# A change to a kernel

A Trainium2 kernel in raw Bass. Each change is traced through the code before it is run; then its result is given, and at the end why.

## The inputs

From the reference program:

~~~python
kernel_name = 'mk_seq_preln_d1_jaxref_r4_d73c2d'
_drawn_inputs = setup_inputs
def setup_inputs(seed: int=0):
    np.random.seed(seed)
    _w = jnp.asarray
    def _L0_attn_setup():
        import jax, jax.numpy as jnp
        import numpy as np
        D_MODEL = 256
        NUM_HEADS = 16
        B, S = (1, 1024)
        key = jax.random.key(seed)
        kx, kq, kk, kv, ko = jax.random.split(key, 5)
        std = (1.0 / D_MODEL) ** 0.5
        def trunc(k):
            return std * jax.random.truncated_normal(k, -3.0, 3.0, (D_MODEL, D_MODEL), dtype=jnp.float32)
        return {'x': jax.random.normal(kx, (B, S, D_MODEL), dtype=jnp.float32), 'W_Q': trunc(kq), 'W_K': trunc(kk), 'W_V': trunc(kv), 'W_O': trunc(ko)}
    _L0_attn_in = _L0_attn_setup()
    def _L0_ffn_setup():
        import jax, jax.numpy as jnp
        import numpy as np
        HIDDEN = 256
        MOE_FF = 128
        SHARED_FF = 704
        NUM_EXPERTS = 16
        TOP_K = 2
        NORM_TOPK = True
        key = jax.random.key(seed)
        ks = jax.random.split(key, 8)
        s = 0.02
        return {'layer_input': jax.random.normal(ks[0], (1, 512, HIDDEN), dtype=jnp.float32), 'gate_w': jax.random.normal(ks[1], (NUM_EXPERTS, HIDDEN), dtype=jnp.float32) * s, 'w_gate_up': jax.random.normal(ks[2], (NUM_EXPERTS, HIDDEN, 2 * MOE_FF), dtype=jnp.float32) * s, 'w_down': jax.random.normal(ks[3], (NUM_EXPERTS, MOE_FF, HIDDEN), dtype=jnp.float32) * s, 'shared_w_gate': jax.random.normal(ks[4], (SHARED_FF, HIDDEN), dtype=jnp.float32) * s, 'shared_w_up': jax.random.normal(ks[5], (SHARED_FF, HIDDEN), dtype=jnp.float32) * s, 'shared_w_down': jax.random.normal(ks[6], (HIDDEN, SHARED_FF), dtype=jnp.float32) * s, 'shared_gate_w': jax.random.normal(ks[7], (1, HIDDEN), dtype=jnp.float32) * s}
    _L0_ffn_in = _L0_ffn_setup()
    _d = {'L0_attn_x': _L0_attn_in['x'], 'L0_attn_W_Q': _L0_attn_in['W_Q'], 'L0_attn_W_K': _L0_attn_in['W_K'], 'L0_attn_W_V': _L0_attn_in['W_V'], 'L0_attn_W_O': _L0_attn_in['W_O'], 'L0_ffn_gate_w': _L0_ffn_in['gate_w'], 'L0_ffn_w_gate_up': _L0_ffn_in['w_gate_up'], 'L0_ffn_w_down': _L0_ffn_in['w_down'], 'L0_ffn_shared_w_gate': _L0_ffn_in['shared_w_gate'], 'L0_ffn_shared_w_up': _L0_ffn_in['shared_w_up'], 'L0_ffn_shared_w_down': _L0_ffn_in['shared_w_down'], 'L0_ffn_shared_gate_w': _L0_ffn_in['shared_gate_w']}
    _x0 = _d['L0_attn_x']
    _d['L0_attn_x'] = jax.random.normal(jax.random.fold_in(jax.random.key(seed), 1), (8, 512, 256), dtype=_x0.dtype)
    del _x0
    return _d
def setup_inputs(seed=0):
    import zlib
    import numpy as np
    out = dict(_drawn_inputs(seed))
    spreads = {}
    factors = {'L0_ffn_gate_w': 7.261,
     'L0_ffn_w_gate_up': 6.734,
     'L0_ffn_w_down': 6.73,
     'L0_ffn_shared_w_gate': 4.117,
     'L0_ffn_shared_w_up': 4.06,
     'L0_ffn_shared_w_down': 4.078,
     'L0_ffn_shared_gate_w': 8.0}
    for name, (base, spread) in spreads.items():
        noise = np.random.default_rng([zlib.crc32(name.encode()), seed]).standard_normal(out[name].shape)
        drawn = base * np.exp(spread * noise) if base else spread * noise
        out[name] = jnp.asarray(drawn.astype(out[name].dtype))
    for name, factor in factors.items():
        out[name] = (out[name] * factor).astype(out[name].dtype)
    return out
~~~

## The kernel

This version passes the check below. Parts that the changes do not touch are left out, as marked.

~~~python
import concourse.bass as bass
from concourse import mybir
from contextlib import ExitStack
P = 128
B, S, D = 8, 512, 256
H, DH = 16, 16
DK = D // P
TB = S // P
NT = B * TB
HU = 8
GH = 4
UNITS = H // HU
GROUPS = HU // GH
STRIP = P // GH
E = 16
LOGITS = E + 1
EPS = 1e-5
NEG = -1.0e30
SCALE = float(DH) ** -0.5
ROW_HH, ROW_HL, ROW_LH = 0, DH, 2 * DH
ROWS_QK = 96
ROW_M = 96
ROWS_ALL = ROW_M + 1
BANK = 512
PAIRS = 5
PAIR = 2 * BANK
def block_of(head, kt):
    width = (TB - kt) * P
    if kt == 0:
        return head // 2, (head % 2) * BANK, width
    if kt == 1:
        return 2 + head // 2, (head % 2) * BANK, width
    if kt == 3:
        return 2 + head // 2, (head % 2) * BANK + 3 * P, width
    return 4, head * 2 * P, width
def max_jobs_of_group():
    return [(3, (h,)) for h in range(GH)] + [(2, (h,)) for h in range(GH)] + [(1, (0, 1)), (1, (2, 3)), (0, (0, 1, 2, 3))]
MAX_JOBS = max_jobs_of_group()
EVEN = [0, 2, 4, 6, 8, 11]
LATE = [0, 0, 0, 4, 8, 11]
WORK_BANKS = 3
def phase_steps(u, with_max, with_scores, split, between):
    steps = []
    for g in range(GROUPS):
        for p in range(PAIRS):
            if with_scores:
                steps.append(("S", (1 - u, g, p)))
            steps += between.get((g, p), [])
            if with_max:
                steps += [("max", (u, g, n)) for n in range(split[g][p], split[g][p + 1])]
    return steps
def steps_of(kind):
    before = kind in ("full", "eighth", "last")
    this = kind in ("first", "full", "eighth")
    after = kind in ("first", "full")
    project = [("xT", 0), ("xT", 1), ("Q", 0), ("K", 0)]
    if kind == "start":
        return [("moments_x", 0)] + project
    def only(condition, *steps):
        return list(steps) if condition else []
    steps = only(before, ("PV", 1))
    steps += phase_steps(0, this, before, (EVEN, EVEN), {(0, 1): only(before, ("oT", 1)), (1, 3): only(before, ("PV", 2))})
    steps += only(this, ("mT", 0), ("Q", 1), ("K", 1)) + only(before, ("oT", 2), ("PV", 3))
    steps += only(this, ("V", 0), ("V", 1)) + only(before, ("oT", 3)) + only(after, ("moments_x", 0))
    steps += phase_steps(1, this, this, (LATE, EVEN), {(0, 1): only(before, ("oTT", 0), ("oTT", 1)),
                                                       (0, 2): only(before, ("O", 0), ("O", 1), ("moments_x1", 0)),
                                                       (1, 3): only(this, ("PV", 0))})
    if after:
        steps += project
    steps += only(this, ("mT", 1), ("oT", 0))
    steps += only(before, ("x2T", 0), ("x2T", 1), ("L", 0), ("L", 1))
    return steps
EMPTIED_BY = {"xT": "dve", "Q": "dve", "K": "dve", "max": "dve", "mT": "act", "V": "act", "oT": "dve", "oTT": "dve",
              "O": "dve", "x2T": "act", "L": "dve"}
SPLIT_STEPS = ("xT", "Q", "K", "oTT")
class Work:
    def __init__(self, it, kind):
        self.steps, self.kind = steps_of(kind), kind
        self.banked = [x for x in self.steps if x[0] in EMPTIED_BY]
        self.it = it
    @staticmethod
    def amount(steps, what):
        if what == "ready":
            return sum(k in EMPTIED_BY for k, _ in steps)
        if what == "hi":
            return sum(k in SPLIT_STEPS for k, _ in steps)
        if what == "chain":
            return sum({"moments_x": TB, "moments_x1": TB, "oT": 1}.get(k, 0) for k, _ in steps)
        if what == "ticks":
            return sum(k in ("moments_x", "moments_x1") for k, _ in steps)
        return sum(EMPTIED_BY.get(k) == what for k, _ in steps)
    def base(self, what):
        if self.kind == "start":
            return 0
        base = self.amount(steps_of("start"), what)
        if self.kind == "first":
            return base
        full, eighth = (self.amount(steps_of(k), what) for k in ("full", "eighth"))
        base += self.amount(steps_of("first"), what)
        if self.kind == "last":
            return base + (B - 2) * full + eighth
        return (self.it - 1) * full + base
    def before(self, what, kind, which):
        return self.base(what) + self.amount(self.steps[:self.steps.index((kind, which))], what)
    def upto(self, what, kind, which):
        return self.base(what) + self.amount(self.steps[:self.steps.index((kind, which)) + 1], what)
    def bank(self, kind, which):
        first = {"start": (), "first": ("start",)}.get(self.kind, ("start", "first"))
        return (sum(self.amount(steps_of(k), "ready") for k in first) + self.banked.index((kind, which))) % WORK_BANKS
    def freed(self, kind, which):
        return EMPTIED_BY[kind], self.upto(EMPTIED_BY[kind], kind, which)
    def needed(self, kind, which):
        n = self.banked.index((kind, which)) - WORK_BANKS
        if n >= 0:
            return [self.freed(*self.banked[n])]
        return [] if self.kind == "start" else [(e, self.base(e)) for e in ("act", "dve")]
assert Work.amount(steps_of("full"), "ready") % WORK_BANKS == 0
def is_number(value, *which):
    return isinstance(value, int) and value in which
class Chain:
    def __init__(self, engine, sem, base=0):
        self.engine, self.sem, self.base, self.n = engine, sem, base, 0
    def step(self, instruction):
        instruction.then_inc(self.sem, 1)
        self.n += 1
    def wait(self):
        self.engine.wait_ge(self.sem, self.base + self.n)
class Ticks(Chain):
    def __init__(self, engine, sem, tiny):
        super().__init__(engine, sem)
        self.tiny = tiny
    def start(self, base):
        self.base, self.n = base, 0
    def tick(self):
        self.wait()
        self.step(self.tiny())
def exact_product(pe, out, stationary, moving, start, stop):
    (s_hi, s_lo), (m_hi, m_lo) = stationary, moving
    pe.matmul(out, s_hi, m_hi, start=start, stop=False)
    pe.matmul(out, s_hi, m_lo, start=False, stop=False)
    return pe.matmul(out, s_lo, m_hi, start=False, stop=stop)
def build_attention(nc, ctx, x, wq, wk, wv, wo, gates, logits_all, qk_dram, x1_dram, xn2_dram, xg_dram):
    f32, f32r, bf16 = mybir.dt.float32, mybir.dt.float32r, mybir.dt.bfloat16
    ALU, ACT, AX = mybir.AluOpType, mybir.ActivationFunctionType, mybir.AxisListType
    def sb(name, shape, dt):
        return ctx.enter_context(nc.sbuf_tensor(name, shape, dt))
    def ps(name, shape):
        return ctx.enter_context(nc.psum_tensor(name, shape, f32))
    def sem(name):
        return ctx.enter_context(nc.semaphore(name))
    wstage = sb("wstage", [P, 4, DK, D], f32)
    w_hi = sb("w_hi", [P, 4, DK, D], f32r)
    w_lo = sb("w_lo", [P, 4, DK, D], f32r)
    gates_sb = sb("gates_sb", [P, DK, LOGITS], f32)
    ident = sb("ident", [P, P], f32)
    ident16 = sb("ident16", [P, P], bf16)
    mask16 = sb("mask16", [P, P], bf16)
    minus_half = sb("minus_half", [P, TB], f32)
    zeros = sb("zeros", [P, 4, D], f32)
    xb = sb("xb", [P, TB, D], f32)
    xn = sb("xn", [P, TB, D], f32)
    xT_hi = sb("xT_hi", [P, DK, S], f32r)
    xT_lo = sb("xT_lo", [P, DK, S], f32r)
    qk_sb = sb("qk_sb", [P, 2, 2, S], f32r)
    q_st = [sb(f"q_st{u}", [P, HU, S], f32r) for u in range(UNITS)]
    k_st = [sb(f"k_st{u}", [P, HU, S], f32r) for u in range(UNITS)]
    v_aug = sb("v_aug", [P, TB, H, STRIP], f32)
    probs = sb("probs", [P, GROUPS, PAIRS * PAIR], f32)
    neg_max = [sb(f"neg_max{u}", [P, TB, HU], f32) for u in range(UNITS)]
    max_row = [sb(f"max_row{u}", [HU, S], f32r) for u in range(UNITS)]
    o_raw = sb("o_raw", [P, 2, S], f32)
    inverse = sb("inverse", [P, TB, GH], f32)
    o_tok = sb("o_tok", [P, TB, D], f32)
    oT_hi, oT_lo = sb("oT_hi", [P, DK, S], f32r), sb("oT_lo", [P, DK, S], f32r)
    xres = sb("xres", [P, TB, D], f32)
    x1 = sb("x1", [P, TB, D], f32)
    xn2 = sb("xn2", [P, TB, D], f32)
    x2T = sb("x2T", [P, DK, S], f32)
    stats = [sb(f"stats{n}", [P, TB, 6], f32) for n in range(2)]
    mean_var = [sb(f"mean_var{n}", [P, TB, 2], f32) for n in range(2)]
    rstd = [sb(f"rstd{n}", [P, TB], f32) for n in range(2)]
    pool_scratch, dve_scratch = sb("pool_scratch", [1, 3], f32), sb("dve_scratch", [1, 1], f32)
    ps_s = ps("ps_s", [P, 2, PAIR])
    ps_o = ps("ps_o", [P, S])
    ps_w = ps("ps_w", [P, WORK_BANKS, BANK])
    weights_in, gates_in = sem("weights_in"), sem("gates_in")
    stack_made = [sem(f"stack_made{u}") for u in range(UNITS)]
    zeros_made, weights_split = sem("zeros_made"), sem("weights_split")
    zero_rows_out = sem("zero_rows_out")
    x_in, xres_in = sem("x_in"), sem("xres_in")
    moments_done = [sem(f"moments_done{n}") for n in range(2)]
    xn_done, xn2_done = sem("xn_done"), sem("xn2_done")
    work_ready = sem("work_ready")
    freed = {"act": sem("freed_by_act"), "dve": sem("freed_by_dve")}
    hi_done = sem("hi_done")
    stack_out = sem("stack_out")
    stack_in = [sem(f"stack_in{u}") for u in range(UNITS)]
    max_row_in = [sem(f"max_row_in{u}") for u in range(UNITS)]
    scores_ready, exp_done, mask_done = sem("scores_ready"), sem("exp_done"), sem("mask_done")
    pv_done, o_copied = sem("pv_done"), sem("o_copied")
    x1_out, xn2_out = sem("x1_out"), sem("xn2_out")
    dve_chain, pool_chain, dve_ticks, pool_ticks = (sem(n) for n in ("dve_chain", "pool_chain", "dve_ticks", "pool_ticks"))
    x_v = x.rearrange("b (t p) d -> b p t d", p=P)
    x1_v = x1_dram.rearrange("(b t p) d -> b p t d", b=B, p=P)
    xn2_v = xn2_dram.rearrange("(b t p) d -> b p t d", b=B, p=P)
    STACK_READS = 6
    def batch(view, b):
        if isinstance(b, int):
            return view[b]
        return view[bass.ds(b, 1)].rearrange("o p t d -> (o p) t d")
    def iterations(engine, body):
        body(0, "first")
        with engine.Fori(1, B - 1) as it:
            body(it, "full")
        body(B - 1, "eighth")
        body(B, "last")
    def has(kind):
        return kind in ("full", "eighth", "last"), kind != "last", kind in ("first", "full")
    def group_of(it, slot):
        return 4 * it + (slot - 4 if slot else 0)
    POOL_CONSTS = 8
    block = ctx.enter_context(nc.Block())
    @block.sync
    def _(sp):
        sp.dma_start(xb[:, :, :], batch(x_v, 0)).then_inc(x_in, 16)
        for n, w in enumerate((wq, wk, wv, wo)):
            sp.dma_start(wstage[:, n], w).then_inc(weights_in, 16)
        sp.dma_start(gates_sb[:, :, :], gates).then_inc(gates_in, 16)
        def stack(w, it, u):
            q = it * UNITS + u
            start = is_number(it, 0)
            sp.wait_ge(freed["dve"], w.freed("K", u)[1])
            for op in range(2):
                sp.dma_start(qk_dram[u, op], qk_sb[:, op].bitcast(f32)).then_inc(stack_out, 16)
            if not start:
                sp.wait_ge(scores_ready, GROUPS * PAIRS * (q - 1))
            else:
                sp.wait_ge(stack_made[u], 3)
            sp.wait_ge(stack_out, 32 * (q + 1))
            for op, (dst, parts) in enumerate(((q_st[u], (0, 0, 1)), (k_st[u], (0, 1, 0)))):
                for n, part in enumerate(parts):
                    src = qk_dram[u, op].rearrange("(j d) r t -> r d j t", d=DH)[part]
                    sp.dma_start(dst[n * DH:(n + 1) * DH].bitcast(f32), src).then_inc(stack_in[u], 16)
        def max_rows(w, it, u):
            sp.wait_ge(freed["act"], w.freed("mT", u)[1])
            sp.dma_start(q_st[u][ROW_M:ROW_M + 1].bitcast(f32).rearrange("o j t -> o (j t)"), max_row[u][:, :].bitcast(f32)).then_inc(max_row_in[u], 16)
        def body(it, kind):
            w = Work(it, kind)
            before, this, after = has(kind)
            if after:
                sp.wait_ge(xn_done, it + 1)
                sp.dma_start(xb[:, :, :], batch(x_v, it + 1)).then_inc(x_in, 16)
            if before:
                sp.wait_ge(x1_out, 16 * it)
                sp.dma_start(xres[:, :, :], batch(x_v, it - 1)).then_inc(xres_in, 16)
            if this:
                max_rows(w, it, 0)
                stack(w, it, 1)
            if kind == "first":
                sp.wait_ge(zeros_made, 1)
                for n in range(MOE_TILES // 4):
                    sp.dma_start(xg_dram[n * 4:(n + 1) * 4].rearrange("t p d -> p t d"), zeros[:, :, :]).then_inc(zero_rows_out, 16)
            if before:
                sp.wait_ge(freed["dve"], w.freed("O", 1)[1])
                sp.dma_start(batch(x1_v, it - 1), x1[:, :, :]).then_inc(x1_out, 16)
                sp.wait_ge(xn2_done, it)
                sp.dma_start(batch(xn2_v, it - 1), xn2[:, :, :]).then_inc(xn2_out, 16)
            if after:
                stack(w, it + 1, 0)
            if this:
                max_rows(w, it, 1)
        stack(Work(0, "start"), 0, 0)
        iterations(sp, body)
        sp.wait_ge(x1_out, 16 * (B + 1))
        sp.wait_ge(xn2_out, 16 * (B + 1))
        sp.wait_ge(zero_rows_out, 16 * (MOE_TILES // 4))
    @block.gpsimd
    def _(pool):
        first = Chain(pool, pool_chain)
        first.step(pool.memset(ident[:, :], 0.0))
        first.step(pool.memset(ident16[:, :], 0.0))
        first.step(pool.memset(mask16[:, :], 0.0))
        first.step(pool.memset(minus_half[:, :], -0.5))
        first.step(pool.memset(v_aug[:, :, :, DH:STRIP], 1.0))
        pool.memset(zeros[:, :, :], 0.0).then_inc(zeros_made, 1)
        pool.memset(pool_scratch[:, 0:1], 0.0).then_inc(x1_out, 16)
        pool.memset(pool_scratch[:, 1:2], 0.0).then_inc(xn2_out, 16)
        first.wait()
        for m in (ident, ident16):
            first.step(pool.affine_select(out=m[:, :], in_=m[:, :], compare_op=ALU.not_equal, fill=1.0, base=0,
                                          pattern=[[-1, P]], channel_multiplier=1))
        first.step(pool.affine_select(out=mask16[:, :], in_=mask16[:, :], compare_op=ALU.is_ge, fill=NEG, base=0,
                                      pattern=[[-1, P]], channel_multiplier=1))
        pool.memset(q_st[0][:, :, :].bitcast(f32), 0.0).then_inc(stack_made[0], 1)
        tiny = first.n
        assert tiny == POOL_CONSTS
        ticks = Ticks(pool, pool_ticks, lambda: pool.tensor_tensor(out=pool_scratch[:, 2:3], in0=minus_half[0:1, 0:1],
                                                                   in1=minus_half[0:1, 0:1], op=ALU.add))
        def layer_norm(n, source, target, base):
            chain = Chain(pool, pool_chain, base)
            mv = mean_var[n]
            chain.step(pool.tensor_scalar(out=rstd[n][:, :], in0=mv[:, :, 1], scalar1=EPS, scalar2=None, op0=ALU.add))
            chain.wait()
            chain.step(pool.tensor_tensor(out=rstd[n][:, :], in0=rstd[n][:, :], in1=minus_half[:, :], op=ALU.pow))
            chain.wait()
            ticks.tick()
            for t in range(TB):
                last = pool.tensor_scalar(out=target[:, t, :], in0=source[:, t, :], scalar1=mv[:, t, 0:1],
                                          scalar2=rstd[n][:, t:t + 1], op0=ALU.subtract, op1=ALU.mult)
            return chain, last
        def masks(q, g):
            for p in range(PAIRS):
                pool.wait_ge(exp_done, PAIRS * (GROUPS * q + g) + p + 1)
                ticks.tick()
                v = probs[:, g, p * PAIR:(p + 1) * PAIR]
                for first_col, step, number in [[(0, BANK, 2)], [(0, BANK, 2), (3 * P, BANK, 2)], [(0, 2 * P, 4)]][(p >= 2) + (p >= 4)]:
                    diagonal = v.rearrange("p (k n) -> p k n", n=step)[:, :, first_col:first_col + P]
                    last = pool.affine_select(out=diagonal, in_=diagonal, compare_op=ALU.is_ge, fill=0.0, base=0,
                                              pattern=[[0, number], [1, P]], channel_multiplier=-1)
                last.then_inc(mask_done, 1)
        LN_STEPS = 2
        def norm_x(it, steps):
            pool.wait_ge(moments_done[0], it + 1)
            ticks.tick()
            _, last = layer_norm(0, xb, xn, steps)
            last.then_inc(xn_done, 1)
        norm_x(0, tiny)
        pool.memset(q_st[1][:, :, :].bitcast(f32), 0.0).then_inc(stack_made[1], 1)
        pool.memset(k_st[1][0:ROW_M].bitcast(f32), 0.0).then_inc(stack_made[1], 1)
        def body(it, kind):
            w = Work(it, kind)
            base = tiny + LN_STEPS if kind == "first" else tiny + 2 * LN_STEPS + (it - 1) * 2 * LN_STEPS
            LN_TICKS, MASK_TICKS = 2, GROUPS * PAIRS
            in_full = 2 * LN_TICKS + UNITS * MASK_TICKS
            ticks.start(LN_TICKS if kind == "first" else (it - 1) * in_full + (2 * LN_TICKS + MASK_TICKS))
            if kind == "last":
                base = base - LN_STEPS
                ticks.base -= LN_TICKS
            before, this, after = has(kind)
            if before:
                for g in range(GROUPS):
                    masks(2 * it - 1, g)
            if after:
                pool.wait_ge(work_ready, w.base("ready"))
                norm_x(it + 1, base)
                base = base + LN_STEPS
            if this:
                masks(2 * it, 0)
            if before:
                pool.wait_ge(moments_done[1], it)
                pool.wait_ge(xn2_out, 16 * it)
                pool.wait_ge(work_ready, w.base("ready"))
                ticks.tick()
                _, last = layer_norm(1, x1, xn2, base)
                last.then_inc(xn2_done, 1)
            if this:
                masks(2 * it, 1)
        iterations(pool, body)
    @block.scalar
    def _(act):
        def step(w, it, kind, which):
            if kind in EMPTIED_BY and kind not in ("max", "oT", "O", "L"):
                act.wait_ge(work_ready, w.upto("ready", kind, which))
                bank = ps_w[:, w.bank(kind, which), :]
            if kind == "xT":
                act.activation(xT_hi[:, which, :], bank, ACT.Copy).then_inc(hi_done, 1)
            elif kind == "Q":
                q = (it + 1) * UNITS if which == 0 and w.kind != "start" else it * UNITS + which
                if not is_number(q, 0):
                    act.wait_ge(stack_out, 32 * q)
                act.activation(qk_sb[:, 0, 0, :], bank, ACT.Copy, scale=SCALE).then_inc(hi_done, 1)
            elif kind == "K":
                act.activation(qk_sb[:, 1, 0, :], bank, ACT.Copy).then_inc(hi_done, 1)
            elif kind == "oTT":
                act.activation(oT_hi[:, which, :], bank, ACT.Copy).then_inc(hi_done, 1)
            elif kind == "mT":
                if w.kind != "first":
                    act.wait_ge(max_row_in[which], 16 * it)
                act.activation(max_row[which][:, :], bank[0:HU, :], ACT.Copy).then_inc(freed["act"], 1)
            elif kind == "V":
                act.activation(v_aug[:, 2 * which:2 * which + 2, :, 0:DH], bank.rearrange("p (t h d) -> p t h d", t=2, h=H), ACT.Copy)\
                   .then_inc(freed["act"], 1)
            elif kind == "x2T":
                act.activation(x2T[:, which, :], bank, ACT.Copy).then_inc(freed["act"], 1)
            elif kind == "S":
                u, g, p = which
                G = GROUPS * (2 * it - u) + g
                if p == 0 and not is_number(G, 0, 1):
                    act.wait_ge(pv_done, G - 1)
                act.wait_ge(scores_ready, PAIRS * G + p + 1)
                act.activation(probs[:, g, p * PAIR:(p + 1) * PAIR], ps_s[:, (PAIRS * g + p) % 2, :], ACT.Exp).then_inc(exp_done, 1)
            elif kind == "PV":
                G = group_of(it, which)
                act.wait_ge(pv_done, G + 1)
                if w.kind != "first":
                    act.wait_ge(work_ready, w.base("ready") if which in (1, 2) else w.upto("ready", "oT", {3: 1, 0: 2}[which]))
                act.activation(o_raw[:, which % 2, :], ps_o[:, :], ACT.Copy).then_inc(o_copied, 1)
        def body(it, kind):
            w = Work(it, kind)
            for name, which in w.steps:
                step(w, it, name, which)
        body(0, "start")
        iterations(act, body)
    @block.vector
    def _(dve):
        at_start = Chain(dve, dve_chain)
        dve.wait_ge(weights_in, 64)
        at_start.step(dve.tensor_copy(w_hi[:, :, :, :], wstage[:, :, :, :]))
        at_start.wait()
        dve.tensor_tensor(out=w_lo[:, :, :, :], in0=wstage[:, :, :, :], in1=w_hi[:, :, :, :].bitcast(f32), op=ALU.subtract)\
           .then_inc(weights_split, 1)
        at_start = at_start.n
        ticks = Ticks(dve, dve_ticks, lambda: dve.memset(dve_scratch[:, :], 0.0))
        def moments(n, source, base):
            chain = Chain(dve, dve_chain, base)
            for t in range(TB):
                chain.step(dve.bn_stats(out=stats[n][:, t, :], in_=source[:, t, :]))
            chain.wait()
            ticks.tick()
            for t in range(TB):
                last = dve.bn_aggr(out=mean_var[n][:, t, :], in_=stats[n][:, t, :])
            last.then_inc(moments_done[n], 1)
            return chain.n
        def lower(w, kind, which, hi_part, lo_part, scale=1.0):
            dve.wait_ge(hi_done, w.upto("hi", kind, which))
            dve.scalar_tensor_tensor(out=lo_part, in0=ps_w[:, w.bank(kind, which), :], scalar=scale,
                                     in1=hi_part.bitcast(f32), op0=ALU.mult, op1=ALU.subtract).then_inc(freed["dve"], 1)
        def step(w, it, kind, which):
            if kind in ("max", "oT", "O", "L"):
                dve.wait_ge(work_ready, w.upto("ready", kind, which))
                bank = ps_w[:, w.bank(kind, which), :]
            if kind == "xT":
                lower(w, kind, which, xT_hi[:, which, :], xT_lo[:, which, :])
            elif kind == "Q":
                lower(w, kind, which, qk_sb[:, 0, 0, :], qk_sb[:, 0, 1, :], SCALE)
            elif kind == "K":
                lower(w, kind, which, qk_sb[:, 1, 0, :], qk_sb[:, 1, 1, :])
            elif kind == "oTT":
                lower(w, kind, which, oT_hi[:, which, :], oT_lo[:, which, :])
            elif kind == "max":
                u, g, n = which
                qt, heads = MAX_JOBS[n]
                width, h = (qt + 1) * P, g * GH + heads[0]
                dve.tensor_reduce(out=neg_max[u][:, qt, h:h + len(heads)],
                                  in_=bank[:, 0:len(heads) * width].rearrange("p (h n) -> p h n", h=len(heads)),
                                  axis=AX.X, op=ALU.max, negate=True).then_inc(freed["dve"], 1)
            elif kind == "oT":
                dve.wait_ge(freed["dve"], w.before("dve", kind, which))
                v = bank.rearrange("p (t h c) -> p t h c", t=TB, h=GH)
                chain = Chain(dve, dve_chain, w.before("chain", kind, which) + at_start)
                chain.step(dve.reciprocal(inverse[:, :, :], v[:, :, :, DH]))
                chain.wait()
                head = {0: 0, 1: GH, 2: HU, 3: HU + GH}[which]
                dve.tensor_tensor(out=o_tok[:, :, head * DH:(head + GH) * DH].rearrange("p t (h d) -> p t h d", h=GH), in0=v[:, :, :, 0:DH],
                                  in1=inverse[:, :, :].unsqueeze(3).to_broadcast([P, TB, GH, DH]), op=ALU.mult).then_inc(freed["dve"], 1)
            elif kind == "O":
                if which == 0:
# ... lines 458 to 474 left out
        def body(it, kind):
            w = Work(it, kind)
            for name, which in w.steps:
                step(w, it, name, which)
        start = Work(0, "start")
        step(start, 0, "moments_x", 0)
        dve.memset(k_st[0][0:ROW_M].bitcast(f32), 0.0).then_inc(stack_made[0], 1)
        dve.memset(k_st[0][ROW_M:P].bitcast(f32), 1.0).then_inc(stack_made[0], 1)
        for name, which in start.steps[1:]:
            step(start, 0, name, which)
        dve.memset(k_st[1][ROW_M:P].bitcast(f32), 1.0).then_inc(stack_made[1], 1)
        iterations(dve, body)
    @block.tensor
    def _(pe):
        def bank_for(w, kind, which):
            for e, count in w.needed(kind, which):
                pe.wait_ge(freed[e], count)
            return ps_w[:, w.bank(kind, which), :]
        def transposed(w, kind, k, source):
            out = bank_for(w, kind, k)
            for t in range(TB):
                last = pe.transpose(out[:, t * P:(t + 1) * P], source[:, t, k * P:(k + 1) * P], ident[:, :])
            last.then_inc(work_ready, 1)
        def project_qk(w, kind, u):
            out, n, cols = bank_for(w, kind, u), ("Q", "K").index(kind), slice(u * P, (u + 1) * P)
            for k in range(DK):
                last = exact_product(pe, out, (w_hi[:, n, k, cols], w_lo[:, n, k, cols]), (xT_hi[:, k, :], xT_lo[:, k, :]),
                                     start=k == 0, stop=k == DK - 1)
            last.then_inc(work_ready, 1)
        def project_tokens(w, kind, which, parts, n):
            out = bank_for(w, kind, which)
            for t in (2 * which, 2 * which + 1):
                for k in range(DK):
                    last = exact_product(pe, out[:, (t % 2) * D:(t % 2 + 1) * D], tuple(v[:, k, t * P:(t + 1) * P] for v in parts),
                                         (w_hi[:, n, k, :], w_lo[:, n, k, :]), start=k == 0, stop=k == DK - 1)
            last.then_inc(work_ready, 1)
        def max_job(w, it, u, g, n):
# ... lines 512 to 514 left out
            if g == 0 and n == 0:
                pe.wait_ge(stack_in[u], STACK_READS * 16 * (it + 1))
            for i, hh in enumerate(heads):
                h = g * GH + hh
                pe.matmul(out[:, i * width:(i + 1) * width], q_st[u][0:ROWS_QK, h, qt * P:(qt + 1) * P], k_st[u][0:ROWS_QK, h, 0:width],
                          start=i == 0, stop=False)
            blocks = out[:, 0:len(heads) * width].rearrange("p (h n) -> p h n", h=len(heads))[:, :, width - P:width]
            last = pe.matmul(blocks, ident16[:, :], mask16[:, :].unsqueeze(1).to_broadcast([P, len(heads), P]), start=False, stop=True)
            last.then_inc(work_ready, 1)
        def score_pair(it, q, u, g, p):
            n = PAIRS * (GROUPS * q + g) + p
            if g == 0 and p == 0:
                pe.wait_ge(max_row_in[u], 16 * (it + 1 - u))
            if not is_number(n, 0, 1):
                pe.wait_ge(exp_done, n - 1)
            for hh in range(GH):
                for kt in range(TB):
                    pair, col, width = block_of(hh, kt)
                    if pair == p:
                        h = g * GH + hh
                        last = pe.matmul(ps_s[:, (PAIRS * g + p) % 2, col:col + width], k_st[u][0:ROWS_ALL, h, kt * P:(kt + 1) * P],
                                         q_st[u][0:ROWS_ALL, h, kt * P:S], start=True, stop=True)
            last.then_inc(scores_ready, 1)
        def p_v(q, u, g):
            G = GROUPS * q + g
            pe.wait_ge(mask_done, PAIRS * (G + 1))
            if not is_number(G, 0):
                pe.wait_ge(o_copied, G)
            for kt in range(TB):
                for hh in range(GH):
                    pair, col, width = block_of(hh, kt)
                    last = pe.matmul(ps_o[hh * STRIP:(hh + 1) * STRIP, kt * P:S], v_aug[:, kt, u * HU + g * GH + hh, :],
                                     probs[:, g, pair * PAIR + col:pair * PAIR + col + width], start=kt == 0, stop=kt == TB - 1)
            last.then_inc(pv_done, 1)
        def max_rows(w, u):
            out = bank_for(w, "mT", u)
            pe.wait_ge(freed["dve"], w.freed("max", (u, GROUPS - 1, len(MAX_JOBS) - 1))[1])
            for t in range(TB):
                last = pe.transpose(out[0:HU, t * P:(t + 1) * P], neg_max[u][:, t, :], ident[:, :])
            last.then_inc(work_ready, 1)
        def step(w, it, kind, which):
# ... lines 556 to 577 left out
            elif kind == "oT":
                G = group_of(it, which)
# ... lines 580 to 605 left out
        def body(it, kind):
            w = Work(it, kind)
            for name, which in w.steps:
                step(w, it, name, which)
# ... lines 610 to 614 left out
FF = 704
FT = (FF + P - 1) // P
FF_LAST = FF - (FT - 1) * P
F = 128
EW = DK * 2 * F + D
MOE_TILES = (2 * B * S + E * (P - 1)) // P
MOE_TILES += -MOE_TILES % 4
TILE_PAIRS = MOE_TILES // 2
X_BANK, UP_BANK, H_BANK, Y_BANK = 0, 2, 4, 6
SLOTS = MOE_TILES * P
HALF = B // 2
def build_routing(nc, ctx, logits_all, slots, tile_expert, weight, gate, shared_up, shared_down, stage, up_parts, down_parts):
    f32, bf16, i32, u32 = mybir.dt.float32, mybir.dt.bfloat16, mybir.dt.int32, mybir.dt.uint32
    ALU, ACT, AX = mybir.AluOpType, mybir.ActivationFunctionType, mybir.AxisListType
    def sb(name, shape, dt=f32):
        return ctx.enter_context(nc.sbuf_tensor(name, shape, dt))
    def sem(name):
        return ctx.enter_context(nc.semaphore(name))
    iota_e, iota_t = sb("iota_e", [P, E]), sb("iota_t", [P, MOE_TILES])
    before, ones = sb("before", [P, P], bf16), sb("ones", [P, P], bf16)
# ... lines 635 to 645 left out
    ps_rank = ctx.enter_context(nc.psum_tensor("ps_rank", [P, NT, E], f32))
    ps_count = ctx.enter_context(nc.psum_tensor("ps_count", [P, NT, E], f32))
# ... lines 648 to 652 left out
    chunks = []
    for src, (hi, lo) in ((shared_up, up_parts), (shared_down, down_parts)):
        width = FF if src is shared_up else EW
        for first in range(0, src.shape[1], width):
            cols = slice(first, first + width)
            chunks.append((src[:, cols], hi[:, cols], lo[:, cols]))
    block = ctx.enter_context(nc.Block())
    @block.sync
    def _(sp):
        for n, (src, _, _) in enumerate(chunks):
            if n >= 2:
                sp.wait_ge(lo_done, n - 1)
            sp.dma_start(stage[:, n % 2, 0:src.shape[1]], src).then_inc(stage_in[n % 2], 16)
    @block.gpsimd
    def _(pool):
        pool.iota(iota_e[:, :], pattern=[[1, E]], base=0, channel_multiplier=0, allow_small_or_imprecise_dtypes=True).then_inc(consts_done, 1)
        pool.iota(iota_t[:, :], pattern=[[1, MOE_TILES]], base=0, channel_multiplier=0, allow_small_or_imprecise_dtypes=True).then_inc(consts_done, 1)
        pool.memset(one_col[:, :], 1.0).then_inc(consts_done, 1)
        pool.memset(ones[:, :], 1.0).then_inc(consts_done, 1)
        pool.memset(before[:, :], 1.0).then_inc(consts_raw, 1)
        pool.wait_ge(consts_raw, 1)
        pool.affine_select(out=before[:, :], in_=before[:, :], compare_op=ALU.is_gt, fill=0.0, base=0,
                           pattern=[[1, P]], channel_multiplier=-1).then_inc(consts_done, 1)
        for n, (_, hi, lo) in enumerate(chunks):
            pool.wait_ge(hi_done, n + 1)
            pool.tensor_tensor(out=lo, in0=stage[:, n % 2, 0:hi.shape[1]], in1=hi.bitcast(f32), op=ALU.subtract).then_inc(lo_done, 1)
    @block.scalar
    def _(act):
        for n, (_, hi, _) in enumerate(chunks):
            if n == 2:
                act.wait_ge(args_ready, 2)
                act.activation(exps[:, :, :], args[:, :, :], ACT.Exp).then_inc(exps_ready, 1)
            act.wait_ge(stage_in[n % 2], 16 * (n // 2 + 1))
            act.activation(hi, stage[:, n % 2, 0:hi.shape[1]], ACT.Copy).then_inc(hi_done, 1)
    @block.tensor
    def _(pe):
        pe.wait_ge(consts_done, 5)
        pe.wait_ge(choices_ready, 1)
        flat = both[:, :, :].rearrange("p t e -> p (t e)")
        pe.matmul(ps_rank[:, :, :].rearrange("p t e -> p (t e)"), before[:, :], flat, start=True, stop=True)
        pe.matmul(ps_count[:, :, :].rearrange("p t e -> p (t e)"), ones[:, :], flat, start=True, stop=True).then_inc(counts_ready, 1)
# ... lines 694 to 696 left out
        def do(instruction):
            chain.step(instruction)
            chain.wait()
# ... lines 700 to 742 left out
def build_ffn(nc, ctx, slots, tile_expert, weight, gate, x1_dram, xn2_dram, xg_dram, yg_dram, y1_dram,
              stage, up_parts, down_parts, experts, out):
    f32, f32r = mybir.dt.float32, mybir.dt.float32r
    ALU, ACT = mybir.AluOpType, mybir.ActivationFunctionType
    def sb(name, shape, dt=f32):
        return ctx.enter_context(nc.sbuf_tensor(name, shape, dt))
    def sem(name):
        return ctx.enter_context(nc.semaphore(name))
# ... lines 751 to 765 left out
    ps = ctx.enter_context(nc.psum_tensor("ps_f", [P, 8, BANK], f32))
# ... lines 767 to 784 left out
    SCATTERS = 2 * TB * 16
    def item(view, n):
        return view[n] if isinstance(n, int) else view[bass.ds(n, 1)].squeeze(0)
    PER = E // HALF
    assert PER % 2 == 0 and PER == TB
    def two_halves(engine, ahead, first_half, between, second_half):
        for start, half in ((0, first_half), (HALF, second_half)):
            if start:
                between()
            ahead(start)
            half(start, True)
            with engine.Fori(start + 1, start + HALF - 1) as b:
                half(b, True)
            half(start + HALF - 1, False)
    def pairs_loop(engine, two_pairs):
        two_pairs(0, True)
        with engine.Fori(2, TILE_PAIRS - 3, 2) as q:
            two_pairs(q, True)
        two_pairs(TILE_PAIRS - 2, False)
    def expert(e, part, lo, hi):
        return ex[:, e, part, lo:hi] if isinstance(e, int) else ex[:, bass.ds(e, 1), part, lo:hi].rearrange("p o n -> p (o n)")
    def width(j):
        return P if j < FT - 1 else FF_LAST
    block = ctx.enter_context(nc.Block())
    @block.sync
    def _(sp):
        def load_xn(b):
            sp.dma_start(xn[:, :, :], item(xn2_v, b)).then_inc(xn_in, 16)
        def load_x1(b):
            sp.wait_ge(x1_left, 16 * b)
            sp.dma_start(x1[:, :, :], item(x1_v, b)).then_inc(x1_in, 16)
        def load_next_xn(b, more):
            if more:
                sp.wait_ge(xT_ready, DK * (b + 1))
                load_xn(b + 1)
        def first_half(b, more):
# ... lines 821 to 825 left out
            for i in range(PER):
                e = b * PER + i
                if not is_number(e, 0, 1):
                    sp.wait_ge(w_split, e - 1)
                sp.dma_start(stage[:, i % 2, :], item(experts, e)).then_inc(stage_in[i % 2], 16)
            sp.wait_ge(y_done, TB * (b + 1))
            sp.dma_start(item(y1_v, b), x1[:, :, :]).then_inc(x1_left, 16)
        def load_pair(q, par):
            if not is_number(q, 0, 1):
                sp.wait_ge(m_xT, q - 1)
            sp.dma_start(xg[:, par], item(xg_pairs, q)).then_inc(moe_in[par], 16)
        def two_pairs(q, more):
            if more:
                load_pair(q + 2, 0)
                load_pair(q + 3, 1)
        def tiles():
            for par in range(2):
                sp.wait_ge(scattered[par], SCATTERS * HALF)
                load_pair(par, par)
            pairs_loop(sp, two_pairs)
            sp.wait_ge(m_xT, TILE_PAIRS)
            load_xn(HALF)
            for par in range(2):
                sp.wait_ge(moe_out[par], 8 * TILE_PAIRS)
            load_y1(0)
        def load_y1(b):
            sp.dma_start(y1[:, :, :], item(y1_v, b)).then_inc(y1_in, 16)
        def second_half(b, more):
            load_x1(b)
            load_next_xn(b, more)
            sp.wait_ge(both_added, 2 * TB * (b - HALF) + TB)
            sp.dma_start(item(out_v, b - HALF), y1[:, :, :]).then_inc(result_out, 16)
            if more:
                sp.wait_ge(result_out, 16 * (b - HALF + 1))
                load_y1(b - HALF + 1)
            sp.wait_ge(both_added, 2 * TB * (b - HALF + 1))
            sp.dma_start(item(out_v, b), x1[:, :, :]).then_inc(x1_left, 16)
# ... lines 863 to 892 left out
    def _(act):
        def split_xT(b):
            for k in range(DK):
                act.wait_ge(xT_ready, b * DK + (k + 1))
                act.activation(xT_hi[:, k, :], ps[:, k, :], ACT.Copy).then_inc(xT_hi_done, 1)
# ... lines 898 to 913 left out
        def first_half(b, more):
            def split_expert(i):
                e = b * PER + i
                act.wait_ge(stage_in[i % 2], 8 * (e - i % 2) + 16)
                act.activation(expert(e, 0, 0, EW), stage[:, i % 2, :], ACT.Copy).then_inc(w_hi_done, 1)
            shared(b, more, split_expert)
        def split_x(q, par):
            act.wait_ge(m_xT, q + 1)
            act.activation(xgT_hi[:, par, :], ps[:, X_BANK + par, :], ACT.Copy).then_inc(m_xT_hi, 1)
        def two_pairs(q, more):
            for par in range(2):
                act.wait_ge(m_up, q + par + 1)
                if not is_number(q, 0):
                    act.wait_ge(m_h, q + par - 1)
                act.activation(silu_e[:, par], ps[:, UP_BANK + par, :].rearrange("p (t f) -> p t f", t=2)[:, :, 0:F], ACT.Silu)\
# ... lines 929 to 934 left out
            for par in range(2):
                act.wait_ge(m_down, q + par + 1)
                if not is_number(q, 0):
                    act.wait_ge(moe_out[par], 8 * q)
                act.activation(y_e[:, par], ps[:, Y_BANK + par, :].rearrange("p (t d) -> p t d", t=2), ACT.Copy).then_inc(m_y, 1)
                act.wait_ge(m_y, q + par + 1)
                act.dma_start(item(yg_pairs, q + par), y_e[:, par]).then_inc(moe_out[par], 16)
        def tiles():
            act.wait_ge(x1_left, 16 * HALF)
            for par in range(2):
                split_x(par, par)
            pairs_loop(act, two_pairs)
        two_halves(act, split_xT, first_half, tiles, shared)
    @block.vector
    def _(dve):
        def split_xT(b):
            for k in range(DK):
                dve.wait_ge(xT_hi_done, b * DK + (k + 1))
                dve.tensor_tensor(out=xT_lo[:, k, :], in0=ps[:, k, :], in1=xT_hi[:, k, :].bitcast(f32), op=ALU.subtract).then_inc(xT_split, 1)
# ... lines 954 to 975 left out
        def add_rows(c, t, n, buffer, done):
            dve.scalar_tensor_tensor(out=buffer[:, t, :], in0=back[:, t, c, :], scalar=weight[:, c, bass.ds(n, 1)],
                                     in1=buffer[:, t, :], op0=ALU.mult, op1=ALU.add).then_inc(done, 1)
        def add_first(m, t, n, buffer):
            dve.wait_ge(gathered[t], (m - t) * 8 + 32)
            add_rows(0, t, n, buffer, first_added)
        def add_second(m, t, n, buffer):
            dve.wait_ge(first_added, m + 1)
            add_rows(1, t, n, buffer, both_added)
        def first_half(b, more):
            def split_expert(i):
                e = b * PER + i
                dve.wait_ge(w_hi_done, e + 1)
                dve.tensor_tensor(out=expert(e, 1, 0, EW), in0=stage[:, i % 2, :], in1=expert(e, 0, 0, EW).bitcast(f32),
                                  op=ALU.subtract).then_inc(w_split, 1)
            shared(b, more, split_expert)
        def split_x(q, par):
            dve.wait_ge(m_xT_hi, q + 1)
            dve.tensor_tensor(out=xgT_lo[:, par, :], in0=ps[:, X_BANK + par, :], in1=xgT_hi[:, par, :].bitcast(f32), op=ALU.subtract)\
               .then_inc(m_xT_split, 1)
        def two_pairs(q, more):
            for par in range(2):
                dve.wait_ge(m_silu, q + par + 1)
                if not is_number(q, 0):
                    dve.wait_ge(m_hT, q + par - 1)
                dve.tensor_tensor(out=h_e[:, par], in0=ps[:, UP_BANK + par, :].rearrange("p (t f) -> p t f", t=2)[:, :, F:2 * F],
# ... lines 1002 to 1008 left out
        def tiles():
            for par in range(2):
                split_x(par, par)
            pairs_loop(dve, two_pairs)
        def second_half(b, more):
            old = b - HALF
            def add_old(t):
                if t == 0:
                    dve.wait_ge(y1_in, 16 * (old + 1))
                add_first(old * 2 * TB + t, t, old * TB + t, y1)
                add_second(old * 2 * TB + t, t, old * TB + t, y1)
# ... lines 1020 to 1028 left out
    def _(pe):
        def transpose_xn(b):
            pe.wait_ge(xn_in, 16 * (b + 1))
            pe.wait_ge(xT_split, b * DK)
            for k in range(DK):
                for t in range(TB):
                    last = pe.transpose(ps[:, k, t * P:(t + 1) * P], xn[:, t, k * P:(k + 1) * P], ident[:, :])
                last.then_inc(xT_ready, 1)
# ... lines 1037 to 1059 left out
        def experts_of(q):
            return [pe.value_load(tile_expert[0:1, bass.ds(q * 2 + t, 1)], min_val=0, max_val=E - 1) for t in range(2)]
        def transpose_x(q, par):
            pe.wait_ge(moe_in[par], 8 * (q - par) + 16)
            if not is_number(q, 0, 1):
                pe.wait_ge(m_xT_split, q - 1)
            for n in range(2 * DK):
                t, k = divmod(n, DK)
                last = pe.transpose(ps[:, X_BANK + par, n * P:(n + 1) * P], xg[:, par, t, k * P:(k + 1) * P], ident[:, :])
            last.then_inc(m_xT, 1)
        def gate_and_up(q, par, chosen):
            pe.wait_ge(m_xT_split, q + 1)
            if not is_number(q, 0, 1):
                pe.wait_ge(m_h, q - 1)
            for n in range(2 * DK):
                t, k = divmod(n, DK)
                last = exact_product(pe, ps[:, UP_BANK + par, t * 2 * F:(t + 1) * 2 * F],
                                     tuple(v[:, par, n * P:(n + 1) * P] for v in (xgT_hi, xgT_lo)),
                                     tuple(expert(chosen[t], part, k * 2 * F, (k + 1) * 2 * F) for part in range(2)),
                                     start=k == 0, stop=k == DK - 1)
            last.then_inc(m_up, 1)
        def transpose_h(q, par):
            pe.wait_ge(m_h, q + 1)
            if not is_number(q, 0, 1):
                pe.wait_ge(m_hT_split, q - 1)
            for t in range(2):
                last = pe.transpose(ps[:, H_BANK + par, t * P:(t + 1) * P], h_e[:, par, t, :], ident[:, :])
            last.then_inc(m_hT, 1)
        def project_down(q, par, chosen):
            pe.wait_ge(m_hT_split, q + 1)
            if not is_number(q, 0, 1):
                pe.wait_ge(m_y, q - 1)
            for t in range(2):
                last = exact_product(pe, ps[:, Y_BANK + par, t * D:(t + 1) * D], tuple(v[:, par, t * P:(t + 1) * P] for v in (hT_hi, hT_lo)),
                                     tuple(expert(chosen[t], part, DK * 2 * F, EW) for part in range(2)), start=True, stop=True)
            last.then_inc(m_down, 1)
        def two_pairs(q, more):
            chosen = []
            for par in range(2):
                chosen.append(experts_of(q + par))
                gate_and_up(q + par, par, chosen[par])
            for par in range(2):
                if more:
                    transpose_x(q + 2 + par, par)
                transpose_h(q + par, par)
            for par in range(2):
                project_down(q + par, par, chosen[par])
        def tiles():
            pe.wait_ge(w_split, E)
            pe.wait_ge(xT_split, HALF * DK)
            pe.wait_ge(h_done, HALF * FT)
            pe.wait_ge(y_done, HALF * TB)
            for par in range(2):
                transpose_x(par, par)
            pairs_loop(pe, two_pairs)
            pe.wait_ge(m_xT_split, TILE_PAIRS)
            pe.wait_ge(m_h, TILE_PAIRS)
            pe.wait_ge(m_hT_split, TILE_PAIRS)
            pe.wait_ge(m_y, TILE_PAIRS)
        pe.wait_ge(ident_made, 2)
        two_halves(pe, transpose_xn, shared, tiles, shared)
def block_program(nc, x, wq, wk, wv, wo, gates, shared_up, shared_down, experts, out):
    f32, i32 = mybir.dt.float32, mybir.dt.int32
    dram = lambda name, shape: nc.dram_tensor(name, shape, f32).ap()
    x1_dram, xn2_dram, y1_dram = (dram(n, [B * S, D]) for n in ("x1_dram", "xn2_dram", "y1_dram"))
    qk_dram = dram("qk_dram", [UNITS, 2, P, 2, S])
    xg_dram, yg_dram = (dram(n, [MOE_TILES, P, D]) for n in ("xg_dram", "yg_dram"))
    with ExitStack() as whole:
        sb = lambda name, shape, dt: whole.enter_context(nc.sbuf_tensor(name, shape, dt))
# ... lines 1129 to 1131 left out
        with ExitStack() as ctx:
            build_attention(nc, ctx, x, wq, wk, wv, wo, gates, logits_all, qk_dram, x1_dram, xn2_dram, xg_dram)
        stage = sb("stage", [P, 2, EW], f32)
        up_parts, down_parts = ([sb(f"{n}_{part}", [P, width], mybir.dt.float32r) for part in ("hi", "lo")]
                                for n, width in (("up", DK * 2 * FF), ("down", FT * D)))
        with ExitStack() as ctx:
# ... lines 1138 to 1141 left out
def kernel(L0_attn_x, L0_attn_W_Q, L0_attn_W_K, L0_attn_W_V, L0_attn_W_O, L0_ffn_gate_w, L0_ffn_w_gate_up, L0_ffn_w_down,
# ... lines 1143 to 1146 left out
    def by_input(w):
        w = np.asarray(w)
        return np.ascontiguousarray(w.T.reshape(-1, P, w.shape[0]).transpose(1, 0, 2))
# ... lines 1150 to 1162 left out
    args = [nc.dram_tensor(n, a.shape, mybir.dt.from_np(a.dtype), kind="ExternalInput").ap() for n, a in arrays.items()]
    out = nc.dram_tensor("out", (B, S, D), mybir.dt.float32, kind="ExternalOutput").ap()
# ... lines 1165 to 1168 left out
~~~

## The check

Each version is built for the chip and then run in the instruction-level simulator with its race detector on. The run must end, and the outputs must be finite and agree with the reference within bounds. A version can fail by a data race, a semaphore race, a deadlock, NaN or inf, wrong values, a read of memory that it has not written, or a refusal by the build. The simulator fills memory that was never written with NaN and refuses most reads of bytes that still belong to an earlier tile. The race detector takes semaphore waits and drains, with what follows from them, as order. Queue order serves between TensorE's matmuls and transposes, except in the row-tile case below; on another engine it does not order a compute instruction's write after an earlier compute instruction's read, whatever the distance. It also counts as data races, when nothing orders them, two engines on one PSUM bank and 32-partition quadrant, reads included; two matmuls from different row tiles of one tiling mode into one bank and quadrant; and two Pool instructions in which different Q7 cores both read or both write the same 16 partitions, the cores being counted from each operand's start partition. A wait on an engine's compute instruction covers its earlier compute instructions. Most reads of SBUF or PSUM bytes last written under another tensor's name are refused, padding included.

## Change 1, to the kernel above

~~~diff
--- before.py
+++ after.py
@@ -203,7 +203,7 @@
     x_v = x.rearrange("b (t p) d -> b p t d", p=P)
     x1_v = x1_dram.rearrange("(b t p) d -> b p t d", b=B, p=P)
     xn2_v = xn2_dram.rearrange("(b t p) d -> b p t d", b=B, p=P)
-    STACK_READS = 6
+    STACK_READS = 4
     def batch(view, b):
         if isinstance(b, int):
             return view[b]
@@ -226,21 +226,21 @@
         for n, w in enumerate((wq, wk, wv, wo)):
             sp.dma_start(wstage[:, n], w).then_inc(weights_in, 16)
         sp.dma_start(gates_sb[:, :, :], gates).then_inc(gates_in, 16)
-        def stack(w, it, u):
-            q = it * UNITS + u
-            start = is_number(it, 0)
+        def stack_out_of_sbuf(w, u):
             sp.wait_ge(freed["dve"], w.freed("K", u)[1])
             for op in range(2):
                 sp.dma_start(qk_dram[u, op], qk_sb[:, op].bitcast(f32)).then_inc(stack_out, 16)
-            if not start:
+        def stack_back(it, u):
+            q = it * UNITS + u
+            if not is_number(it, 0):
                 sp.wait_ge(scores_ready, GROUPS * PAIRS * (q - 1))
             else:
                 sp.wait_ge(stack_made[u], 3)
             sp.wait_ge(stack_out, 32 * (q + 1))
-            for op, (dst, parts) in enumerate(((q_st[u], (0, 0, 1)), (k_st[u], (0, 1, 0)))):
-                for n, part in enumerate(parts):
-                    src = qk_dram[u, op].rearrange("(j d) r t -> r d j t", d=DH)[part]
-                    sp.dma_start(dst[n * DH:(n + 1) * DH].bitcast(f32), src).then_inc(stack_in[u], 16)
+            q_parts, k_parts = (qk_dram[u, op].rearrange("(j d) r t -> r d j t", d=DH) for op in range(2))
+            for dst, src in ((q_st[u][0:DH], q_parts[0]), (q_st[u][DH:3 * DH].rearrange("(r d) j t -> r d j t", r=2), q_parts),
+                             (k_st[u][0:2 * DH].rearrange("(r d) j t -> r d j t", r=2), k_parts), (k_st[u][2 * DH:3 * DH], k_parts[0])):
+                sp.dma_start(dst.bitcast(f32), src).then_inc(stack_in[u], 16)
         def max_rows(w, it, u):
             sp.wait_ge(freed["act"], w.freed("mT", u)[1])
             sp.dma_start(q_st[u][ROW_M:ROW_M + 1].bitcast(f32).rearrange("o j t -> o (j t)"), max_row[u][:, :].bitcast(f32)).then_inc(max_row_in[u], 16)
@@ -255,7 +255,8 @@
                 sp.dma_start(xres[:, :, :], batch(x_v, it - 1)).then_inc(xres_in, 16)
             if this:
                 max_rows(w, it, 0)
-                stack(w, it, 1)
+                stack_out_of_sbuf(w, 1)
+                stack_back(it, 1)
             if kind == "first":
                 sp.wait_ge(zeros_made, 1)
                 for n in range(MOE_TILES // 4):
@@ -266,10 +267,13 @@
                 sp.wait_ge(xn2_done, it)
                 sp.dma_start(batch(xn2_v, it - 1), xn2[:, :, :]).then_inc(xn2_out, 16)
             if after:
-                stack(w, it + 1, 0)
+                stack_out_of_sbuf(w, 0)
             if this:
                 max_rows(w, it, 1)
-        stack(Work(0, "start"), 0, 0)
+            if after:
+                stack_back(it + 1, 0)
+        stack_out_of_sbuf(Work(0, "start"), 0)
+        stack_back(0, 0)
         iterations(sp, body)
         sp.wait_ge(x1_out, 16 * (B + 1))
         sp.wait_ge(xn2_out, 16 * (B + 1))
~~~

### Trace

1. The diff, hunk by hunk.
 - `STACK_READS = 4` (was 6) is used in `pe.wait_ge(stack_in[u], STACK_READS * 16 * (it + 1))`.
 - `stack` is split. `stack_out_of_sbuf(w, u)` writes `qk_dram[u, op]` from `qk_sb` and increments `stack_out`. `stack_back(it, u)` reads `qk_dram` into `q_st[u]` and `k_st[u]` and increments `stack_in[u]`.
 - Six reads become four. Two of them use a destination `[DH:3 * DH].rearrange("(r d) j t -> r d j t", r=2)` or `[0:2 * DH]` with the same rearrange.
 - For u=1 both calls stay together.
 - For u=0 of the next batch, `stack_back(it + 1, 0)` moves behind `max_rows(w, it, 1)`. The start calls are split the same way.

2. Counts on `stack_in`. The tuple has four entries, each `.then_inc(stack_in[u], 16)`, so one stack gives 64. PE waits 4·16·(it+1): 64 for it=0, 256 for it=3, 512 for it=7. Unit 0 gets its stack at the start and from bodies 0 to 6 (`after`), which is eight. Unit 1 gets one in each body 0 to 7 (`this`), also eight. Totals are 512 each. The only printed user of the constant is `max_job`, so the counts agree.

3. Contents. The old q parts were (0,0,1): rows 0-15 hi, 16-31 hi, 32-47 lo. The new ones are rows 0-15 from `q_parts[0]` and rows 16-47 from `q_parts` with r=0,1, hence hi then lo. The old k parts were (0,1,0). The new ones are rows 0-31 hi, lo, then rows 32-47 `k_parts[0]`. The intended contents match, and so do the shapes: [16, 8, 512] on both sides of the single ones, [2, 16, 8, 512] on both sides of the double ones.

4. Does the later `stack_back(it + 1, 0)` close a cycle? SP first waits in `max_rows(w, it, 1)` for ACT's copy of ("mT", 1). PE reaches ("mT", 1) after the phase of unit 1 and the projections. Those need `stack_in[1]` of this batch and `max_row_in[0]`, both issued earlier in the SP body. The first use of the new unit-0 stack is a max job of body it+1, behind ("mT", 1) in `steps_of`. The wait `scores_ready >= 10*(q - 1)` for it=0 has q=2, so 10: the scores of unit 0 of batch 0, issued in the second `phase_steps` of body 0. For it=6, q=14 and the value is 130, reached in body 6. No cycle appears.

5. Is `max_rows(w, it, 1)` still safe ahead of the stack? It writes row 96 of `q_st[1]`. The last readers are the unit-1 scores of batch it-1, issued by PE in the first phase of body it. The wait on `freed["act"]` for ("mT", 1) follows PE's transposes, which are later in PE's queue. Since a wait on a compute instruction covers its engine's earlier compute instructions, that write is ordered. For batch 0 it must follow Pool's memset of `q_st[1]`. `stack_back(0, 1)` waits `stack_made[1]` at 3 earlier on SP, which covers it. Row 96 of `q_st[0]` comes after `stack_back(0, 0)` likewise.

6. Is `qk_dram` reused too soon? `stack_out_of_sbuf(w, 0)` in body it overwrites `qk_dram[0]`. It waits for DVE's ("K", 0), behind PE's projection, behind PE's max jobs of unit 0, which waited for the whole previous `stack_in[0]`. The earlier reads are complete. `stack_back(it + 1, 0)` waits `stack_out >= 32*(q + 1)`. With q=2 that is 96: start, body-0 unit 1 and body-0 unit 0 give 32 each, 96 in all. The increments are all required, so a partial mix cannot satisfy it. ACT's ("Q", 0) waits 32·q before `qk_sb` is overwritten, and this is unchanged.

7. Are the new readbacks ordered against PE's old reads of `q_st[0]` and `k_st[0]`? The scores wait on 10·(q-1) covers both the scores of unit 0 and the earlier max jobs on the same queue. The move only delays the writes.

8. Is the new destination legal? `q_st[0]` is [128, 8, 512] of 4 bytes, so a partition row holds 16,384 bytes. The slice `[16:48]` viewed as `r d j t` has these steps: r is 16 partitions with count 2, d is 1 partition with count 16, j is 512 elements with count 8, and t is 1. Partition movement therefore sits in dim 0 and also in dim 1.

9. Could the two partition dims merge into one of 32? On the destination the steps fit, since 16·1 = 16. The source cannot follow: in `qk_dram[u, op]`, [P, 2, S], r steps 512 elements and d steps 1024, while 16 steps of d give 16,384. The source has to keep r and d separate. The destination's j and t merge (512·8 contiguous); the source's j steps 16,384 elements. The source's four levels remain, and the destination as written has its partitions in two dims.

10. What does that pattern do? The Trainium skill's DMA page (DMA: Bandwidth & Descriptors) says that an SBUF-side pattern whose non-leading dim steps whole partitions is mis-addressed. Only dim 0 selects a partition, and later steps run along that partition's own row; the example there, `(k p) f -> p k f`, is of the same family. Its exemption is for a destination walked through a shape register, and the printed `dma_start` shows none.

11. Followed with numbers: with dim 0 = r, only partitions 16 and 32 are addressed for `q_st`, and 0 and 16 for `k_st`. Each d step moves 16,384 bytes along the row. At d=15 the offset is 245,760 bytes past the slice's start, above the 224 KiB (229,376 bytes) that a partition has. So the pattern leaves its tensor and the backed memory. Rows 17-31 and 33-47 of `q_st` would keep their memset zeros, and scores would lose terms. The old code had one DMA per part, partition in dim 0 alone, and never met this.

12. Where is it met first? The SBUF reach is static in every call, so a builder that enforces the partition rule refuses it before anything runs. If the build lets it through, the first `stack_back(0, 0)` runs outside `q_st[0]`: an access out of bounds or wrong scores. If the simulator reads the pattern flat, steps 2 to 7 find nothing wrong and the version passes. The printed lines do not settle which.

13. Weighing: semaphore counts, moved waits and contents all close. The fault found is the destination with partitions in two dims, used twice in every `stack_back`. It is certain on every schedule as a breach of the hardware's addressing rule. The forecast is a refusal of that operand, with wrong values or an access out of bounds next, and a pass if the flat reading is accepted.

Verdict before the run: the build refuses it (chance of passing: 32 in 100).

### Result

The version was refused by the build.

~~~text
AssertionError: Cannot rearrange SBTensorHandle or PSumTensorHandle across different partitions
  line 1137, in block_program: build_attention(nc, ctx, x, wq, wk, wv, wo, gates, logits_all, qk_dram, x1_dram, xn2_dram, xg_dram)
  line 223, in build_attention: @block.sync
  line 276, in _: stack_back(0, 0)
  line 241, in stack_back: for dst, src in ((q_st[u][0:DH], q_parts[0]), (q_st[u][DH:3 * DH].rearrange("(r d) j t -> r d j t", r=2), q_parts),
~~~

## Trying a fix

Steps 8 and 12 found this: the build stops at `stack_back(0, 0)` on `q_st[u][DH:3 * DH].rearrange(...)`, which splits partitions; `k_st[u][0:2 * DH]` does too. A repair needs one partition dim per read, so six reads and `STACK_READS = 6`. The split and the later readback stay.

~~~diff
--- before.py
+++ after.py
@@ -204,5 +204,5 @@
     x1_v = x1_dram.rearrange("(b t p) d -> b p t d", b=B, p=P)
     xn2_v = xn2_dram.rearrange("(b t p) d -> b p t d", b=B, p=P)
-    STACK_READS = 4
+    STACK_READS = 6
     def batch(view, b):
         if isinstance(b, int):
@@ -238,8 +238,8 @@
                 sp.wait_ge(stack_made[u], 3)
             sp.wait_ge(stack_out, 32 * (q + 1))
-            q_parts, k_parts = (qk_dram[u, op].rearrange("(j d) r t -> r d j t", d=DH) for op in range(2))
-            for dst, src in ((q_st[u][0:DH], q_parts[0]), (q_st[u][DH:3 * DH].rearrange("(r d) j t -> r d j t", r=2), q_parts),
-                             (k_st[u][0:2 * DH].rearrange("(r d) j t -> r d j t", r=2), k_parts), (k_st[u][2 * DH:3 * DH], k_parts[0])):
-                sp.dma_start(dst.bitcast(f32), src).then_inc(stack_in[u], 16)
+            for op, (dst, parts) in enumerate(((q_st[u], (0, 0, 1)), (k_st[u], (0, 1, 0)))):
+                for n, part in enumerate(parts):
+                    src = qk_dram[u, op].rearrange("(j d) r t -> r d j t", d=DH)[part]
+                    sp.dma_start(dst[n * DH:(n + 1) * DH].bitcast(f32), src).then_inc(stack_in[u], 16)
         def max_rows(w, it, u):
             sp.wait_ge(freed["act"], w.freed("mT", u)[1])
~~~

Each destination is now 16 partitions in dim 0, the form that the passing kernel builds. Six increments of 16 give 96 per stack, matching `STACK_READS * 16 * (it + 1)`. The remaining risk is the moved `stack_back(it + 1, 0)`, which the refusal kept from running: its wait for 10 * (2 * it + 1) scores is met before ("mT", 1), and the next body reads the stack only later. A hidden race or deadlock looks unlikely. Chance of passing: 91 in 100.

The patched version passed the check.

The run confirms that the build accepts the six reads and that the count of 96 and the later `stack_back(it + 1, 0)` hold together in the simulator; the patched version was not run on a chip. The patch cures the fault and adds no wait. It gives up the merge of six reads into four and keeps the split of `stack` and the delayed readback.

## Why change 1 failed

On the SBUF side a DMA takes its partition from dim 0 alone, as the Trainium skill's DMA page says. The builder's own rule, as the message puts it, is that an `SBTensorHandle`, as these raw Bass tensors are, may not be rearranged across different partitions, so a `rearrange` may not split its partition dim. Before the change each destination was `dst[n * DH:(n + 1) * DH]`, with 16 partitions in dim 0, and in these reads a leading dim was split only on `qk_dram`, a DRAM tensor.

On a chip. The build refuses this version, so no program exists and nothing reaches a chip.

The trace in hindsight. The forecast was right, and for the real cause. Steps 8 and 10 decided it. Step 12 left open whether the build enforces the rule; the result settles it. The numbers 4·16·8 = 512, 10·(14 - 1) = 130 and 15·16,384 = 245,760 all recount. Step 2 rested partly on `max_job`, some of whose lines are left out, though the wait itself is printed. The later readback of steps 4 to 7 stands in the patched version, which passed with it.

To carry over. When several DMAs are merged into one, check that every SBUF-side operand still has its partitions in dim 0 alone; in raw Bass a `rearrange` that splits the partition dim of an SBUF tensor (an `SBTensorHandle`, as the message has it) is refused by the builder, while a split of the leading dim of a DRAM tensor, as in `"(j d) r t -> r d j t"` on `qk_dram`, is accepted.
